# AdaLN transformer block: causal attention, then top-2 mixture of experts

A Trainium2 kernel in raw Bass, and a series of changes to it. Each change is traced through the code, then its result is given.

Eight batches of 512 tokens pass through a software pipeline. In step `t` of `timeline` the engines normalise and project batch `t + 2`, score batch `t + 1`, exponentiate batch `t`, project the attention output of batch `t - 1` and route batch `t - 2`. Each step is cut into `UB = 44` score units, and each compute engine runs its own copy of the step with its part of the work placed at fixed values of `s`. Queries and keys are split into three bf16 parts that travel through DRAM into `qrows` and `krows`, scores rotate over three PSUM banks, and routed rows are scattered to `slots`. After the pipeline, 16 half-expert passes (two for each of eight experts) run matmul, Gelu and matmul, and scatter their rows to `picks` for the final sum. Named semaphores with cumulative counts order all cross-engine work.

## The inputs

The reference program's inputs, by name, type and shape:

~~~text
L0_attn_x: float32 [8, 512, 128]
L0_attn_Q: float32 [128, 16, 8]
L0_attn_K: float32 [128, 16, 8]
L0_attn_V: float32 [128, 16, 8]
L0_attn_O: float32 [128, 128]
L0_ffn_Wr: float32 [128, 8]
L0_ffn_br: float32 [8]
L0_ffn_W1: float32 [8, 128, 512]
L0_ffn_b1: float32 [8, 512]
L0_ffn_W2: float32 [8, 512, 128]
L0_ffn_b2: float32 [8, 128]
L0_c: float32 [8, 128]
L0_wmod: float32 [128, 768]
~~~

## The kernel

This version passes the check below. Parts that the changes do not touch are left out, as marked.

~~~python
from contextlib import ExitStack
import concourse.bass as bass
from concourse import mybir
F32 = mybir.dt.float32
BF16 = mybir.dt.bfloat16
U32 = mybir.dt.uint32
ALU = mybir.AluOpType
ACT = mybir.ActivationFunctionType
AX = mybir.AxisListType
P = 128
B, T, C, H = 8, 512, 128, 16
D = C // H
NT = T // P
N = B * T
E = 8
FF = 512
NF = FF // P
CAP = N * 2 // E
ROW = C + 2
FAR = 1.0e6
NEG = -3.0e38
EPS = 1e-5
SCALE = float(D) ** 0.5
HALVES = 2
HH = H // HALVES
ORDER = [0, 2, 4, 6, 1, 3, 5, 7]
PARTS = 3
QROWS = PARTS * D
SROWS = 96
MROW = 96
UNITS = ([(0, p, 1) for p in range(8)] + [(1, p, 1) for p in range(8)]
         + [(2, p, 2) for p in range(0, 8, 2)] + [(3, p, 4) for p in range(0, 8, 4)])
UH = len(UNITS)
UB = HALVES * UH
GROUPS = [range(0, 4), range(4, 8), range(8, 12), range(12, 16), range(16, 20), range(20, 22)]
GB = HALVES * len(GROUPS)
AT = {7: 0, 11: 1, 15: 2, 19: 3, 21: 4, 3: 5}
SRING = 3
PRING = UH // 2
def width(kind):
    return T - P * kind
def group_of(u):
    return [n for n, g in enumerate(GROUPS) if u in g][0]
def sbank(s):
    return s % SRING if s < UB - UB % SRING else s - (UB - UB % SRING)
# ... lines 46 to 49 left out
def adaln_moe_kernel(nc, x, wq, wk, wv, wo, wr, br, w1, b1, w2, b2, cT, wmod, out):
    ctx = ExitStack()
    with ctx:
        def sb(name, shape, dt=F32):
            return ctx.enter_context(nc.sbuf_tensor(name, shape, dt))
        def sem(name):
            return ctx.enter_context(nc.semaphore(name))
        qd = nc.dram_tensor("q_parts_dram", [QROWS, H, T], BF16).ap()
        kd = nc.dram_tensor("k_parts_dram", [5 * D, H, T], BF16).ap()
        modd = nc.dram_tensor("mod_dram", [B, 4 * C], F32).ap()
        slots = nc.dram_tensor("slots_dram", [E * CAP, ROW], F32).ap()
        picks = nc.dram_tensor("picks_dram", [2 * N, C], F32).ap()
        xall = sb("xall", [P, B, NT, C])
        modB = sb("modB", [P, B, 4 * C])
        qrows = sb("qrows", [P, 2, H, T], BF16)
        krows = sb("krows", [P, 2, H, T], BF16)
        prob = sb("prob", [P, PRING, T])
        vpad = sb("vpad", [P, 2, NT, H, 32])
# ... lines 68 to 104 left out
        k32 = sb("k32", [P, T])
        qpart = sb("qpart", [P, PARTS, T], BF16)
        kpart = sb("kpart", [P, PARTS, T], BF16)
        vtmp = sb("vtmp", [P, NT, C])
        negmax = sb("negmax", [P, 2, 4, HH])
        negrest = sb("negrest", [P, 2, 4, HH])
        mparts = sb("mparts", [P, 2, 4, PARTS, HH], BF16)
        mT = sb("mT", [PARTS * HH, 2, T], BF16)
        oS = sb("oS", [P, 2, T])
        rsum = sb("rsum", [P, 2, 16, 2])
# ... lines 115 to 138 left out
        over = sb("over", [P, 2, NT])
        index = sb("index", [P, 2, 2, NT], U32)
        qf = qrows[:, :, :, :].rearrange("p a h t -> p (a h t)").bitcast(F32)
        kf = krows[:, :, :, :].rearrange("p a h t -> p (a h t)").bitcast(F32)
        hid = qf[:, 0:2 * NF * T].rearrange("p (a k t) -> p a k t", a=2, k=NF)
        slotT = qf[:, 4096:4096 + 2 * T].rearrange("p (a t) -> p a t", a=2)
# ... lines 145 to 148 left out
        gate = sb("gate", [P, 4, NT])
        dest = sb("dest", [P, 4, NT], U32)
        ps = ctx.enter_context(nc.psum_tensor("ps", [P, 8, T], F32))
        SB_, TB, OB, M0, M1 = 0, SRING, 5, 6, 7
# ... lines 153 to 157 left out
        q_mm k_mm v_mm q_copied k_copied v_copied q1 q2 q3 qr k1 k2 k3 kr v_placed
        qk_stored half0_loaded half1_loaded
        scored maxed n1 nr n2 nr2 n3 m_tr m_copied mrow0_in mrow1_in
        shifted expd masked pved o_copied o_tr o_rec o_norm oT_tr oT_copied proj_mm proj_ga x1_done
        s2_sum s2_cen s2_sq s2_var s2_v s2_rstd s2_norm h2_a h2_b rows_a rows_b h2T_tr h2T_copied logit_mm
        r_log r_top1 r_eq1 r_pick1 r_best1 r_hot1 r_log2 r_top2 r_eq2 r_pick2 r_best2 r_hot2 r_sel
        g_gap g_exp g_den g_one g_two id_set rank_mm r_rank r_carry r_slot r_prod r_prod2 r_myrank r_myslot
        r_over r_index scattered id_next
        w_in0 w_in1 slot_in0 slot_in1 slot_tr slot_T hid_mm hid_done y_mm y_add y_done gate_done dest_done picked0 picked1
        two_sum two_gb x2_done out_done""".split()
        S = {n: sem(n) for n in names}
        two_in = [sem(f"two_in{b}") for b in range(B)]
        block = ctx.enter_context(nc.Block())
        def begun(b):
            return not isinstance(b, int) or 0 <= b < B
        def earlier(b, back=1):
            return not isinstance(b, int) or b >= back
        def timeline(eng, step):
            for t in range(-2, B + 2):
                step(t, t % 2)
        @block.sync
        def _(sp):
            sp.dma_start(xall[:, 0], x[0].rearrange("(j p) c -> p j c", p=P)).then_inc(S["x0_in"], 16)
            sp.dma_start(cT_sb[:, :], cT).then_inc(S["mod_w_in"], 16)
            sp.dma_start(wmod_sb, wmod).then_inc(S["mod_w_in"], 16)
            sp.dma_start(wq_sb[:, :], wq).then_inc(S["wqkv_in"], 16)
            sp.dma_start(wk_sb[:, :], wk).then_inc(S["wqkv_in"], 16)
            sp.dma_start(wv_sb[:, :], wv).then_inc(S["wqkv_in"], 16)
            sp.dma_start(xall[:, 1:B], x[1:B].rearrange("b (j p) c -> p b j c", p=P)).then_inc(S["x_in"], 16)
            sp.dma_start(wo_sb[:, :], wo).then_inc(S["wo_in"], 16)
            sp.dma_start(wr_sb[:, :], wr).then_inc(S["route_w_in"], 16)
            sp.dma_start(br_sb[:, :], br.partition_broadcast(P)).then_inc(S["route_w_in"], 16)
            sp.dma_start(b1_sb[:, :], b1).then_inc(S["b_in"], 16)
            sp.dma_start(b2_sb[:, :, :], b2.partition_broadcast(P)).then_inc(S["b_in"], 16)
            sp.wait_ge(S["mod_out"], 3)
            sp.dma_start(modd, mrow).then_inc(S["mod_stored"], 16)
            sp.wait_ge(S["mod_stored"], 16)
# ... lines 195 to 200 left out
            def load_rows(b, par, half):
                heads = slice(half * HH, (half + 1) * HH)
                done = S["half0_loaded" if half == 0 else "half1_loaded"]
                for j in range(PARTS):
                    r = slice(j * QROWS, (j + 1) * QROWS)
                    sp.dma_start(qrows[r, par, heads], qd[:, heads]).then_inc(done, 16)
                    sp.dma_start(krows[r, par, heads], kd[j * D:j * D + QROWS, heads]).then_inc(done, 16)
            def load_maxima(b, par, half):
                heads = slice(half * HH, (half + 1) * HH)
                sp.wait_ge(S["m_copied"], 2 * b + half + 1)
                for i in range(PARTS):
                    sp.dma_start(qrows[MROW + i:MROW + i + 1, par, heads],
                                 mT[i * HH:(i + 1) * HH, half]).then_inc(S[f"mrow{half}_in"], 16)
            def step(t, u):
                prep, att = t + 2, t
                if begun(att):
                    load_maxima(att, u, 1)
                if begun(prep):
                    if earlier(prep):
                        sp.wait_ge(S["half0_loaded"], 96 * prep)
                        sp.wait_ge(S["half1_loaded"], 96 * prep)
                    sp.wait_ge(S["q3"], prep + 1)
                    sp.dma_start(qd.rearrange("(a d) h t -> (d h) a t", a=PARTS), qpart[:, :, :])\
                      .then_inc(S["qk_stored"], 16)
                    sp.wait_ge(S["k3"], prep + 1)
                    sp.dma_start(kd[0:QROWS].rearrange("(a d) h t -> (d h) a t", a=PARTS), kpart[:, :, :])\
                      .then_inc(S["qk_stored"], 16)
                    sp.dma_start(kd[QROWS:5 * D].rearrange("(a d) h t -> (d h) a t", a=2), kpart[:, 0:2, :])\
                      .then_inc(S["qk_stored"], 16)
                    sp.wait_ge(S["qk_stored"], 48 * (prep + 1))
                    if not earlier(prep, 2):
                        sp.wait_ge(S[f"cleared{u}"], 1)
                    if begun(att):
                        sp.wait_ge(S["shifted"], UB * att + UH)
                    load_rows(prep, u, 0)
                if begun(t + 1):
                    load_maxima(t + 1, 1 - u, 0)
                if begun(prep):
                    if begun(att):
                        sp.wait_ge(S["shifted"], UB * att + UB)
                    load_rows(prep, u, 1)
            timeline(sp, step)
            def load_slots(n, q, e):
                if earlier(n, 2):
# ... lines 245 to 256 left out
            for n in range(4):
                load_slots(n, n, n // 2)
            with sp.Fori(1, E // 2) as i:
                for q in range(4):
                    if q % 2 == 0:
# ... lines 262 to 266 left out
            for b in range(B):
                for k in range(2):
                    sp.dma_start(two[:, b, k], pv[b, k]).then_inc(two_in[b], 16)
            with sp.Fori(0, B) as b:
                sp.wait_ge(S["x2_done"], b + 1)
                sp.dma_start(out[b].rearrange("(j p) c -> p j c", p=P), xall[:, b]).then_inc(S["out_done"], 16)
            sp.wait_ge(S["out_done"], 16 * B)
        @block.tensor
        def _(pe):
# ... lines 276 to 287 left out
            pe.wait_ge(S["mod_row"], 1)
            def prepare(b, u, s):
                if s == 11:
                    pe.wait_ge(S["s1_norm"], b + 1)
                    if begun(b - 2):
                        pe.wait_ge(S["m_copied"], 2 * b - 2)
                    elif earlier(b):
                        pe.wait_ge(S["v_copied"], b)
                    for j in range(NT):
                        last = nc.tensor.transpose(ps[:, M1, j * P:(j + 1) * P], l1[:, j, :], ident[:, :])
                    last.then_inc(S["s1_tr"], 1)
                if s == 14:
                    pe.wait_ge(S["h1_ready"], b + 1)
                    mm(ps[:, M1, :], wq_sb[:, :], h1T[:, :], start=True, stop=True).then_inc(S["q_mm"], 1)
                if s == 17:
                    pe.wait_ge(S["q_copied"], b + 1)
                    mm(ps[:, M1, :], wk_sb[:, :], h1T[:, :], start=True, stop=True).then_inc(S["k_mm"], 1)
                if s == 20:
                    pe.wait_ge(S["k_copied"], b + 1)
                    for j in range(NT):
                        last = mm(ps[:, M1, j * P:(j + 1) * P], h1T[:, j * P:(j + 1) * P], wv_sb[:, :],
                                  start=True, stop=True)
                    last.then_inc(S["v_mm"], 1)
            def maxima_T(b, half):
                pe.wait_ge(S["n3"], 2 * b + half + 1)
                for j in range(NT):
                    last = nc.tensor.transpose(m1b[0:PARTS * HH, j * P:(j + 1) * P],
                                               mparts[:, half, j].rearrange("p a h -> p (a h)"), identb[:, :])
                last.then_inc(S["m_tr"], 1)
            def score(b, u, s):
# ... lines 318 to 326 left out
                for i in range(nh):
                    h = half * HH + pos + i
                    mm(bank[:, i * w:(i + 1) * w], qrows[0:SROWS, u, h, qb * P:(qb + 1) * P],
                       krows[0:SROWS, u, h, 0:w], start=(i == 0), stop=False, skip_group_check=True)
                diag = bank[:, 0:nh * w].rearrange("p (n w) -> p n w", n=nh)[:, :, qb * P:w]
                mm(diag, identb[:, :], mask[:, 0:nh, :], start=False, stop=True,
# ... lines 333 to 407 left out
            def route(b, u, s):
                if s == 15:
                    pe.wait_ge(S["r_sel"], b + 1)
                    pe.wait_ge(S["r_log"], b + 1)
                    if begun(b + 1):
                        pe.wait_ge(S["oT_copied"], b + 2)
                    for j in range(NT + 1):
                        reg = ps[:, M0, j * E:(j + 1) * E]
                        for k in range(j):
                            last = mm(reg, onesb[:, :], sel[:, k, :], start=(k == 0), stop=(j == NT and k == j - 1))
                        if j < NT:
                            last = mm(reg, upper[:, :], sel[:, j, :], start=(j == 0), stop=True)
                    last.then_inc(S["rank_mm"], 1)
            def step(t, u):
                for s in range(UB):
                    if begun(t + 2):
                        prepare(t + 2, u, s)
                    if begun(t - 1):
                        output(t - 1, 1 - u, s)
                    if begun(t - 2):
                        route(t - 2, u, s)
                    if s == 5 and begun(t):
                        pe.wait_ge(S["m_copied"], 2 * t + 1)
                        maxima_T(t, 1)
                    if s == 28 and begun(t):
                        if begun(t - 1):
                            pe.wait_ge(S["proj_ga"], t)
                        sums_T(t, 0)
                    if s == 30 and begun(t + 1):
                        if begun(t + 2):
                            pe.wait_ge(S["v_copied"], t + 3)
                        else:
                            pe.wait_ge(S["m_copied"], 2 * t + 2)
                        maxima_T(t + 1, 0)
                    if begun(t + 1):
                        score(t + 1, 1 - u, s)
                    if begun(t):
                        shifted(t, u, s)
                    half, v = divmod(s, UH)
                    if v in AT:
                        g = AT[v]
                        if g < 5 and begun(t):
                            values(t, u, half, g)
                        if g == 5 and half == 1 and begun(t):
                            values(t, u, 0, g)
                        if g == 5 and half == 0 and begun(t - 1):
                            values(t - 1, 1 - u, 1, g)
            timeline(pe, step)
            def up(n, q, pair):
                if q % 2 == 0:
# ... lines 458 to 487 left out
            for n in range(4):
                up(n + 1, (n + 1) % 4, (n + 1) // 4)
                slots_T(n + 2, (n + 2) % 4, (n + 2) // 2)
                down(n, n, n // 2)
            with pe.Fori(1, E // 2 - 1) as i:
                for q in range(4):
                    up(4 * i + q + 1, (q + 1) % 4, i + (q + 1) // 4)
# ... lines 495 to 503 left out
        def _(act):
# ... lines 505 to 509 left out
            act.wait_ge(S["mod_T"], 2)
            def prepare(b, u, s):
                if s == 3:
                    act.wait_ge(S["s1_cen"], b + 1)
                    if earlier(b):
                        act.wait_ge(S["s1_var"], b)
                    fn(l1q[:, :, :], l1[:, :, :], ACT.Square).then_inc(S["s1_sq"], 1)
                if s == 12:
                    act.wait_ge(S["s1_tr"], b + 1)
                    fn(h1T[:, :], ps[:, M1, :], ACT.Identity, bias=saT[:, bass.ds(b, 1)],
                       scale=caT[:, bass.ds(b, 1)]).then_inc(S["h1_ready"], 1)
                if s == 15:
                    act.wait_ge(S["q_mm"], b + 1)
                    if earlier(b):
                        act.wait_ge(S["q3"], b)
                    fn(q32[:, :], ps[:, M1, :], ACT.Copy).then_inc(S["q_copied"], 1)
                if s == 18:
                    act.wait_ge(S["k_mm"], b + 1)
                    if earlier(b):
                        act.wait_ge(S["k3"], b)
                    fn(k32[:, :], ps[:, M1, :], ACT.Copy).then_inc(S["k_copied"], 1)
                if s == 21:
                    act.wait_ge(S["v_mm"], b + 1)
                    if earlier(b):
                        act.wait_ge(S["v_placed"], b)
                    fn(vtmp[:, :, :], ps[:, M1, :].rearrange("p (j c) -> p j c", j=NT), ACT.Copy)\
                        .then_inc(S["v_copied"], 1)
            def copy_maxima(b, half):
                act.wait_ge(S["m_tr"], 2 * b + half + 1)
                if earlier(b):
                    act.wait_ge(S[f"mrow{half}_in"], 48 * b)
                fn(mT[:, half, :], m1b[0:PARTS * HH, 0:T], ACT.Copy).then_inc(S["m_copied"], 1)
            def exps(b, u, s):
                half, (kind, pos, nh) = s // UH, UNITS[s % UH]
                w = nh * width(kind)
                if s == 0 and not earlier(b):
                    act.wait_ge(S["mod_stored"], 16)
                act.wait_ge(S["shifted"], UB * b + s + 1)
# ... lines 548 to 550 left out
                elif earlier(b):
                    act.wait_ge(S["pved"], GB * (b - 1) + len(GROUPS) + group_of((v + UB) % UH) + 1)
                fn(prob[:, s % PRING, 0:w], ps[:, TB + s % 2, 0:w], ACT.Exp, scale=SCALE)\
                    .then_inc(S["expd"], 1)
            def copy_sums(b, half):
# ... lines 556 to 582 left out
            def route(b, u, s):
                if s == 10:
                    act.wait_ge(S["g_gap"], b + 1)
                    if earlier(b):
                        act.wait_ge(S["g_two"], b)
                    fn(gexp[:, :], gap[:, :], ACT.Exp).then_inc(S["g_exp"], 1)
            def step(t, u):
                for s in range(UB):
                    if begun(t):
                        exps(t, u, s)
                    if begun(t + 2):
                        prepare(t + 2, u, s)
                    if begun(t - 1):
                        output(t - 1, 1 - u, s)
                    if begun(t - 2):
                        route(t - 2, u, s)
                    if s == 6 and begun(t):
                        copy_maxima(t, 1)
                    if s == 26 and begun(t):
                        copy_sums(t, 0)
                    if s == 31 and begun(t + 1):
                        copy_maxima(t + 1, 0)
            timeline(act, step)
            def gelu(n, q, e):
                if not earlier(n):
                    act.wait_ge(S["b_in"], 32)
                if earlier(n, 2):
                    act.wait_ge(S["y_mm"], n - 1)
                for k in range(NF):
                    act.wait_ge(S["hid_mm"], NF * n + k + 1)
                    fn(hid[:, q % 2, k, :], ps[:, k, :], ACT.Gelu,
                       bias=b1_sb[:, bass.ds(NF * e + k, 1)]).then_inc(S["hid_done"], 1)
            for n in range(2 * E):
                gelu(n, n % 4, n // 2)
        @block.vector
        def _(dve):
            tt, ts, red = nc.vector.tensor_tensor, nc.vector.tensor_scalar, nc.vector.tensor_reduce
            stt, cp = nc.vector.scalar_tensor_tensor, nc.vector.tensor_copy
            dve.wait_ge(S["c_exp"], 1)
            ts(csig[:, :], csig[:, :], 1.0, None, ALU.add).then_inc(S["c_one"], 1)
            dve.wait_ge(S["c_one"], 1)
            nc.vector.reciprocal(csig[:, :], csig[:, :]).then_inc(S["c_rec"], 1)
            dve.wait_ge(S["c_rec"], 1)
            dve.wait_ge(S["mod_w_in"], 32)
            tt(csilu[:, :], csig[:, :], cT_sb[:, :], ALU.mult).then_inc(S["c_silu"], 1)
            dve.wait_ge(S["modT_mm"], 1)
            cp(saT[:, :], ps[:, M0, 0:B]).then_inc(S["mod_T"], 1)
            ts(caT[:, :], ps[:, M0, B:2 * B], 1.0, None, ALU.add).then_inc(S["mod_T"], 1)
            dve.wait_ge(S["mod_row"], 1)
            ts(msgn, mrow, 0.0, 2.0, ALU.is_ge, ALU.mult).then_inc(S["mod_sgn"], 1)
            dve.wait_ge(S["mod_sgn"], 1)
            ts(msgn, msgn, 1.0, None, ALU.subtract).then_inc(S["mod_sgn1"], 1)
# ... lines 635 to 641 left out
            ts(mrow[:, 2 * C:3 * C], mrow[:, 2 * C:3 * C], 1.0, None, ALU.add).then_inc(S["mod_out"], 1)
            nc.vector.memset(carry[:, :], 0.0).then_inc(S["carry0"], 1)
            dve.wait_ge(S["carry0"], 1)
            dve.wait_ge(S["consts_b"], 2)
            def prepare(b, u, s):
                if s == 0:
                    if isinstance(b, int) and b < 2:
                        dve.wait_ge(S["x_in" if b else "x0_in"], 16)
                    if earlier(b):
                        dve.wait_ge(S["s1_cen"], b)
                    red(l1s[:, 0, :], xall[:, b], AX.X, ALU.add).then_inc(S["s1_sum"], 1)
                if s == 2:
                    dve.wait_ge(S["s1_sum"], b + 1)
                    if earlier(b):
                        dve.wait_ge(S["s1_tr"], b)
                    stt(l1[:, :, :], l1s[:, 0, :].unsqueeze(2).to_broadcast([P, NT, C]), -1.0 / C, xall[:, b],
                        ALU.mult, ALU.add).then_inc(S["s1_cen"], 1)
                if s == 5:
                    dve.wait_ge(S["s1_sq"], b + 1)
                    if earlier(b):
                        dve.wait_ge(S["s1_v"], b)
                    red(l1s[:, 1, :], l1q[:, :, :], AX.X, ALU.add).then_inc(S["s1_var"], 1)
                if s == 9:
                    dve.wait_ge(S["s1_rstd"], b + 1)
                    tt(l1[:, :, :], l1[:, :, :], l1s[:, 3, :].unsqueeze(2).to_broadcast([P, NT, C]), ALU.mult)\
                        .then_inc(S["s1_norm"], 1)
                for (z, z32, part, s1) in (("q", q32, qpart, 16), ("k", k32, kpart, 20)):
                    if s == s1:
                        dve.wait_ge(S[z + "_copied"], b + 1)
                        if earlier(b):
                            dve.wait_ge(S["qk_stored"], 48 * b)
                        cp(part[:, 0, :], z32[:, :]).then_inc(S[z + "1"], 1)
                    if s == s1 + 3:
                        dve.wait_ge(S[z + "r"], b + 1)
                        cp(part[:, 1, :], z32[:, :]).then_inc(S[z + "2"], 1)
            def maximum(b, s):
                half, (kind, pos, nh) = s // UH, UNITS[s % UH]
                w = width(kind)
                dve.wait_ge(S["scored"], UB * b + s + 1)
                if s % UH == 0 and earlier(b):
                    dve.wait_ge(S["nr"], 2 * b + half - 1)
                red(negmax[:, half, NT - 1 - kind, pos:pos + nh],
                    ps[:, SB_ + sbank(s), 0:nh * w].rearrange("p (n w) -> p n w", n=nh),
                    AX.X, ALU.max, negate=True).then_inc(S["maxed"], 1)
            def split_maxima(b, half, n):
                z = 2 * b + half
                def part(i):
                    return mparts[:, half, :, i, :]
                if n == 0:
                    dve.wait_ge(S["maxed"], UB * b + UH * (half + 1))
                    if earlier(b):
                        dve.wait_ge(S["m_tr"], z - 1)
                    cp(part(0), negmax[:, half]).then_inc(S["n1"], 1)
                if n == 1:
                    dve.wait_ge(S["n1"], z + 1)
                    tt(negrest[:, half], negmax[:, half], part(0), ALU.subtract).then_inc(S["nr"], 1)
                if n == 2:
                    dve.wait_ge(S["nr"], z + 1)
                    cp(part(1), negrest[:, half]).then_inc(S["n2"], 1)
                if n == 3:
                    dve.wait_ge(S["n2"], z + 1)
                    tt(part(2), negrest[:, half], part(1), ALU.subtract).then_inc(S["n3"], 1)
            def normalise(b, half, n):
                z = 2 * b + half
                sums = ps[:, M0, :].rearrange("p (x c) -> p x c", c=32)
                if n == 0:
                    dve.wait_ge(S["o_tr"], z + 1)
                    if earlier(b):
                        dve.wait_ge(S["o_norm"], 2 * z - 2)
                    nc.vector.reciprocal(rsum[:, half], sums[:, :, D:2 * D + 2:D + 1]).then_inc(S["o_rec"], 1)
                else:
                    dve.wait_ge(S["o_rec"], z + 1)
                    if earlier(b):
                        dve.wait_ge(S["oT_tr"], b)
                    i = n - 1
                    dst = on[:, :, half * 64:half * 64 + 64].rearrange("p j (g c) -> p j g c", g=4)
                    src = sums.rearrange("p (j g) c -> p j g c", g=4)
                    rs = rsum[:, half].rearrange("p (j g) i -> p j g i", g=4)
                    tt(dst[:, :, :, D * i:D * i + D], src[:, :, :, (D + 1) * i:(D + 1) * i + D],
                       rs[:, :, :, i:i + 1].to_broadcast([P, NT, 4, D]), ALU.mult).then_inc(S["o_norm"], 1)
            def output(b, u, s):
                if s in (8, 9, 10):
                    normalise(b, 1, s - 8)
                if s == 21:
                    dve.wait_ge(S["proj_mm"], b + 1)
# ... lines 727 to 752 left out
            def over_experts(v):
                return v.unsqueeze(2).to_broadcast([P, NT, E])
            def over_tiles(v):
                return v.unsqueeze(1).to_broadcast([P, NT, E])
            def route(b, u, s):
# ... lines 758 to 789 left out
                    stt(lg2[:, :, :], hot[:, 0], NEG, lg[:, :, :], ALU.mult, ALU.add).then_inc(S["r_log2"], 1)
                if s == 8:
                    dve.wait_ge(S["r_top2"], b + 1)
                    if earlier(b):
                        dve.wait_ge(S["g_exp"], b)
                    tt(gap[:, :], top[:, 1, :], top[:, 0, :], ALU.subtract).then_inc(S["g_gap"], 1)
                if s == 12:
                    dve.wait_ge(S["r_hot2"], b + 1)
                    if earlier(b):
                        dve.wait_ge(S["rank_mm"], b)
                    tt(sel[:, :, :], hot[:, 0], hot[:, 1], ALU.add).then_inc(S["r_sel"], 1)
                    dve.wait_ge(S["g_exp"], b + 1)
                    ts(gden[:, :], gexp[:, :], 1.0, None, ALU.add).then_inc(S["g_den"], 1)
                if s == 14:
                    dve.wait_ge(S["g_den"], b + 1)
                    if earlier(b):
                        dve.wait_ge(S["scattered"], 16 * 2 * NT * b)
                    nc.vector.reciprocal(rows[:, u, 0, :, C], gden[:, :]).then_inc(S["g_one"], 1)
                if s == 15:
                    dve.wait_ge(S["g_one"], b + 1)
                    tt(rows[:, u, 1, :, C], gexp[:, :], rows[:, u, 0, :, C], ALU.mult).then_inc(S["g_two"], 1)
                if s == 17:
                    dve.wait_ge(S["rank_mm"], b + 1)
                    if earlier(b):
                        dve.wait_ge(S["r_prod"], b)
                        dve.wait_ge(S["r_carry"], b)
                    tt(rank[:, :, :], ps[:, M0, 0:NT * E].rearrange("p (j e) -> p j e", j=NT),
                       over_tiles(carry[:, :]), ALU.add).then_inc(S["r_rank"], 1)
                    dve.wait_ge(S["r_rank"], b + 1)
                    tt(carry[:, :], ps[:, M0, NT * E:(NT + 1) * E], carry[:, :], ALU.add)\
                        .then_inc(S["r_carry"], 1)
                if s == 18:
                    dve.wait_ge(S["r_rank"], b + 1)
                    if earlier(b):
                        dve.wait_ge(S["r_prod2"], b)
                    tt(slot[:, :, :], rank[:, :, :], over_tiles(eoff[:, :]), ALU.add).then_inc(S["r_slot"], 1)
                if s == 19:
                    if earlier(b):
                        dve.wait_ge(S["r_myrank"], b)
                        dve.wait_ge(S["r_myslot"], b)
                    dve.wait_ge(S["r_hot2"], b + 1)
                    for k in range(2):
                        last = tt(prod[:, k], hot[:, k], rank[:, :, :], ALU.mult)
                    last.then_inc(S["r_prod"], 1)
                if s == 20:
                    dve.wait_ge(S["r_slot"], b + 1)
                    for k in range(2):
                        last = tt(prod2[:, k], hot[:, k], slot[:, :, :], ALU.mult)
                    last.then_inc(S["r_prod2"], 1)
                if s == 21:
# ... lines 840 to 844 left out
                    dve.wait_ge(S["r_prod2"], b + 1)
                    if earlier(b):
                        dve.wait_ge(S["r_index"], b)
                    red(myslot[:, :, :], prod2[:, :, :, :], AX.X, ALU.add).then_inc(S["r_myslot"], 1)
                if s == 23:
                    dve.wait_ge(S["r_myrank"], b + 1)
                    ts(over[:, :, :], myrank[:, :, :], float(CAP), FAR, ALU.is_ge, ALU.mult).then_inc(S["r_over"], 1)
                if s == 24:
                    dve.wait_ge(S["r_over"], b + 1)
                    dve.wait_ge(S["r_myslot"], b + 1)
                    if earlier(b):
                        dve.wait_ge(S["scattered"], 16 * 2 * NT * b)
                    tt(index[:, u], myslot[:, :, :], over[:, :, :], ALU.add).then_inc(S["r_index"], 1)
            def step(t, u):
                for s in range(UB):
                    if isinstance(t, int) and t == -2 and s in (10, 26):
                        z = s // 26
                        nc.vector.memset(qrows[64:P, z].bitcast(U32), 0).then_inc(S[f"clear{z}"], 1)
                    if isinstance(t, int) and t == -2 and s in (30, 43):
                        z = s // 43
                        dve.wait_ge(S[f"clear{z}"], 2)
                        nc.vector.memset(krows[MROW:MROW + PARTS, z, :, :], 1.0).then_inc(S[f"cleared{z}"], 1)
                    if begun(t + 1):
                        maximum(t + 1, s)
                    if s < 4 and begun(t):
                        split_maxima(t, 1, s)
                    if 23 <= s < 27 and begun(t + 1):
                        split_maxima(t + 1, 0, s - 23)
                    if begun(t - 2):
                        route(t - 2, u, s)
                    if begun(t + 2):
                        prepare(t + 2, u, s)
                    if begun(t - 1):
                        output(t - 1, 1 - u, s)
                    if s in (30, 31, 33) and begun(t):
                        normalise(t, 0, (30, 31, 33).index(s))
            timeline(dve, step)
            def slots_copy(n, q, e):
                dve.wait_ge(S["slot_tr"], n + 1)
                if earlier(n, 2):
                    dve.wait_ge(S["hid_mm"], NF * (n - 1))
                cp(slotT[:, q % 2, :], ps[:, 6, :]).then_inc(S["slot_T"], 1)
                if earlier(n, 4):
                    dve.wait_ge(S[f"picked{q % 2}"], 16 * NT * (e - 1))
                    dve.wait_ge(S["y_done"], n - 3)
                cp(gate[:, q, :], slotin[:, q % 2, :, C]).then_inc(S["gate_done"], 1)
                cp(dest[:, q, :], slotin[:, q % 2, :, C + 1]).then_inc(S["dest_done"], 1)
            def finish(n, q, e):
                dve.wait_ge(S["y_mm"], n + 1)
                if earlier(n):
                    dve.wait_ge(S["y_done"], n)
                tt(ysum, ps[:, 4 + q % 2, :].rearrange("p (j c) -> p j c", j=NT),
                   b2_sb[:, bass.ds(e, 1), :].to_broadcast([P, NT, C]), ALU.add).then_inc(S["y_add"], 1)
                dve.wait_ge(S["y_add"], n + 1)
# ... lines 899 to 906 left out
            for n in range(4):
                slots_copy(n + 2, (n + 2) % 4, (n + 2) // 2)
                finish(n, n, n // 2)
            with dve.Fori(1, E // 2 - 1) as i:
                for q in range(4):
                    slots_copy(4 * i + q + 2, (q + 2) % 4, 2 * i + (q + 2) // 2)
# ... lines 913 to 924 left out
        def _(pool):
            sel_, tt, ts = nc.gpsimd.affine_select, nc.gpsimd.tensor_tensor, nc.gpsimd.tensor_scalar
            ms = nc.gpsimd.memset
            ms(ident[:, :], 0.0).then_inc(S["ident0"], 1)
            ms(identb[:, :], 0.0).then_inc(S["ident0"], 1)
            ms(mask[:, :, :], 0.0).then_inc(S["ident0"], 1)
            ms(upper[:, :], 1.0).then_inc(S["ident0"], 1)
            ms(empty[:, :], 0.0).then_inc(S["ident0"], 1)
            ms(onesb[:, :], 1.0).then_inc(S["consts"], 1)
            ms(vhalf[:, :], -0.5).then_inc(S["consts"], 1)
            ms(zeros[:, :], 0.0).then_inc(S["consts"], 1)
            pool.wait_ge(S["ident0"], 5)
            ms(empty[:, C + 1:C + 2], FAR).then_inc(S["consts"], 1)
            sel_(out=ident[:, :], in_=ident[:, :], compare_op=ALU.not_equal, fill=1.0, base=0,
                 pattern=[[-1, P]], channel_multiplier=1).then_inc(S["consts"], 1)
            sel_(out=identb[:, :], in_=identb[:, :], compare_op=ALU.not_equal, fill=1.0, base=0,
                 pattern=[[-1, P]], channel_multiplier=1).then_inc(S["consts"], 1)
            sel_(out=mask[:, :, :], in_=mask[:, :, :], compare_op=ALU.is_ge, fill=NEG, base=0,
                 pattern=[[0, 4], [-1, P]], channel_multiplier=1).then_inc(S["consts"], 1)
            sel_(out=upper[:, :], in_=upper[:, :], compare_op=ALU.is_gt, fill=0.0, base=0,
                 pattern=[[1, P]], channel_multiplier=-1).then_inc(S["consts"], 1)
            nc.gpsimd.iota(erev[:, :], [[-1, E]], base=E, channel_multiplier=0,
                           allow_small_or_imprecise_dtypes=True).then_inc(S["consts_b"], 1)
            nc.gpsimd.iota(eoff[:, :], [[CAP, E]], base=0, channel_multiplier=0,
                           allow_small_or_imprecise_dtypes=True).then_inc(S["consts_b"], 1)
            nc.gpsimd.iota(tokid[:, :, :], [[N, 2], [P, NT]], base=0, channel_multiplier=1,
                           allow_small_or_imprecise_dtypes=True).then_inc(S["id_next"], 1)
            def clear(z):
                ms(krows[:, z].bitcast(U32), 0).then_inc(S[f"clear{z}"], 1)
            def clear_values():
                ms(vpad[:, :, :, :, :], 0.0).then_inc(S["vclear"], 1)
                pool.wait_ge(S["vclear"], 1)
                vslot = vpad[:, :, :, :, :].rearrange("p a j (x i) c -> p (a j x) i c", i=2)
                for i in range(2):
                    ms(vslot[:, :, i, (D + 1) * i + D], 1.0).then_inc(S["vones"], 1)
            def prepare(b, u, s):
                if s == 6:
                    pool.wait_ge(S["s1_var"], b + 1)
                    ts(l1s[:, 2, :], l1s[:, 1, :], 1.0 / C, EPS, ALU.mult, ALU.add).then_inc(S["s1_v"], 1)
                if s == 7:
                    pool.wait_ge(S["s1_v"], b + 1)
                    if earlier(b):
                        pool.wait_ge(S["s1_norm"], b)
                    tt(l1s[:, 3, :], l1s[:, 2, :], vhalf[:, :], ALU.pow).then_inc(S["s1_rstd"], 1)
                for (z, z32, part, s1) in (("q", q32, qpart, 17), ("k", k32, kpart, 21)):
                    if s == s1:
                        pool.wait_ge(S[z + "1"], b + 1)
                        tt(z32[:, :], z32[:, :], part[:, 0, :], ALU.subtract).then_inc(S[z + "r"], 1)
                    if s == s1 + 3:
                        pool.wait_ge(S[z + "2"], b + 1)
                        if earlier(b):
                            pool.wait_ge(S["qk_stored"], 48 * b)
                        tt(part[:, 2, :], z32[:, :], part[:, 1, :], ALU.subtract).then_inc(S[z + "3"], 1)
# ... lines 978 to 1021 left out
            def route(b, u, s):
                if s == 12:
                    pool.wait_ge(S["id_next"], b + 1)
                    if earlier(b):
                        pool.wait_ge(S["scattered"], 16 * 2 * NT * b)
                    nc.gpsimd.tensor_copy(rows[:, u, :, :, C + 1], tokid[:, :, :]).then_inc(S["id_set"], 1)
                if s == 14:
                    pool.wait_ge(S["id_set"], b + 1)
                    ts(tokid[:, :, :], tokid[:, :, :], float(T), None, ALU.add).then_inc(S["id_next"], 1)
                if s == 26:
                    pool.wait_ge(S["r_index"], b + 1)
                    pool.wait_ge(S["g_two"], b + 1)
                    pool.wait_ge(S["rows_b"], b + 1)
                    pool.wait_ge(S["prefilled"], 32)
                if s >= 26 and s < 42 and s % 2 == 0:
                    k, j = divmod((s - 26) // 2, NT)
                    pool.indirect_dma_start(slots, bass.IndirectOffsetOnAxis(index[:, u, k, j:j + 1], 0),
                                            rows[:, u, k, j, :], None, bounds_check=E * CAP - 1,
                                            oob_is_err=False).then_inc(S["scattered"], 16)
            def step(t, u):
                for s in range(UB):
                    if isinstance(t, int) and t == -2:
                        if s == 8:
                            clear(0)
                        if s == 26:
                            clear_values()
                            clear(1)
                    if begun(t):
                        causal(t, s)
                    if s == 5 and begun(t + 1):
                        place_values(t + 1, 1 - u)
                    if begun(t + 2):
                        prepare(t + 2, u, s)
                    if begun(t - 1):
                        output(t - 1, 1 - u, s)
                    if begun(t - 2):
                        route(t - 2, u, s)
            timeline(pool, step)
            def send(n, q):
                pool.wait_ge(S["y_done"], n + 1)
                for j in range(NT):
                    pool.indirect_dma_start(picks, bass.IndirectOffsetOnAxis(dest[:, q, j:j + 1], 0),
                                            yout[:, q % 2, j, :], None, bounds_check=2 * N - 1,
                                            oob_is_err=False).then_inc(S[f"picked{q % 2}"], 16)
            for n in range(2 * E):
                send(n, n % 4)
            with pool.Fori(0, B) as b:
                pool.wait_ge(S["two_gb"], b + 1)
                tt(xall[:, b], xall[:, b], two[:, b, 0], ALU.add).then_inc(S["x2_done"], 1)
def kernel(L0_attn_x, L0_attn_Q, L0_attn_K, L0_attn_V, L0_attn_O, L0_ffn_Wr, L0_ffn_br, L0_ffn_W1,
           L0_ffn_b1, L0_ffn_W2, L0_ffn_b2, L0_c, L0_wmod):
    import numpy as np
    import concourse.bacc as bacc
    from concourse.bass_utils import run_bass_kernel_spmd
    heads = [half * HH + h for half in range(HALVES) for h in ORDER]
    def by_position(w):
        return np.asarray(w)[:, heads, :].transpose(0, 2, 1).reshape(C, C)
    arrays = {
        "x": L0_attn_x,
        "wq": by_position(L0_attn_Q),
        "wk": by_position(L0_attn_K),
        "wv": np.asarray(L0_attn_V).reshape(C, C),
        "wo": L0_attn_O,
        "wr": L0_ffn_Wr,
# ... lines 1086 to 1095 left out
    aps = [nc.dram_tensor(n, a.shape, mybir.dt.from_np(a.dtype), kind="ExternalInput").ap()
           for n, a in arrays.items()]
    out = nc.dram_tensor("out_0", (B, T, C), F32, kind="ExternalOutput").ap()
# ... lines 1099 to 1102 left out
~~~

## The check

Each version is built for the chip and then run in the instruction-level simulator with its race detector on. The run must end, and the outputs must be finite and agree with the reference within bounds. A version can fail by a data race (a PSUM bank conflict among them), a semaphore race, a deadlock, NaN or inf, wrong values, a read of memory that it has not written, or a refusal by the build. The simulator fills memory that was never written with NaN and refuses most reads of bytes that still belong to an earlier tile.

## Change 1, to the kernel above

~~~diff
--- before.py
+++ after.py
@@ -20,7 +20,7 @@
 FAR = 1.0e6
 NEG = -3.0e38
 EPS = 1e-5
-SCALE = float(D) ** 0.5
+SCALE = float(D) ** -0.5
 HALVES = 2
 HH = H // HALVES
 ORDER = [0, 2, 4, 6, 1, 3, 5, 7]
@@ -612,8 +612,11 @@
                     act.wait_ge(S["hid_mm"], NF * n + k + 1)
                     fn(hid[:, q % 2, k, :], ps[:, k, :], ACT.Gelu,
                        bias=b1_sb[:, bass.ds(NF * e + k, 1)]).then_inc(S["hid_done"], 1)
-            for n in range(2 * E):
-                gelu(n, n % 4, n // 2)
+            for n in range(4):
+                gelu(n, n, n // 2)
+            with act.Fori(1, E // 2) as i:
+                for q in range(4):
+                    gelu(4 * i + q, q, 2 * i + q // 2)
         @block.vector
         def _(dve):
             tt, ts, red = nc.vector.tensor_tensor, nc.vector.tensor_scalar, nc.vector.tensor_reduce
@@ -860,10 +863,6 @@
                     if isinstance(t, int) and t == -2 and s in (10, 26):
                         z = s // 26
                         nc.vector.memset(qrows[64:P, z].bitcast(U32), 0).then_inc(S[f"clear{z}"], 1)
-                    if isinstance(t, int) and t == -2 and s in (30, 43):
-                        z = s // 43
-                        dve.wait_ge(S[f"clear{z}"], 2)
-                        nc.vector.memset(krows[MROW:MROW + PARTS, z, :, :], 1.0).then_inc(S[f"cleared{z}"], 1)
                     if begun(t + 1):
                         maximum(t + 1, s)
                     if s < 4 and begun(t):
@@ -950,7 +949,9 @@
             nc.gpsimd.iota(tokid[:, :, :], [[N, 2], [P, NT]], base=0, channel_multiplier=1,
                            allow_small_or_imprecise_dtypes=True).then_inc(S["id_next"], 1)
             def clear(z):
-                ms(krows[:, z].bitcast(U32), 0).then_inc(S[f"clear{z}"], 1)
+                ms(krows[64:P, z].bitcast(U32), 0).then_inc(S[f"clear{z}"], 1)
+                pool.wait_ge(S[f"clear{z}"], 2)
+                ms(krows[MROW:MROW + PARTS, z, :, :], 1.0).then_inc(S[f"cleared{z}"], 1)
             def clear_values():
                 ms(vpad[:, :, :, :, :], 0.0).then_inc(S["vclear"], 1)
                 pool.wait_ge(S["vclear"], 1)
@@ -1063,8 +1064,9 @@
                     pool.indirect_dma_start(picks, bass.IndirectOffsetOnAxis(dest[:, q, j:j + 1], 0),
                                             yout[:, q % 2, j, :], None, bounds_check=2 * N - 1,
                                             oob_is_err=False).then_inc(S[f"picked{q % 2}"], 16)
-            for n in range(2 * E):
-                send(n, n % 4)
+            with pool.Fori(0, E // 2) as i:
+                for q in range(4):
+                    send(4 * i + q, q)
             with pool.Fori(0, B) as b:
                 pool.wait_ge(S["two_gb"], b + 1)
                 tt(xall[:, b], xall[:, b], two[:, b, 0], ALU.add).then_inc(S["x2_done"], 1)
~~~

The change sets `SCALE` to `D ** -0.5`, narrows the `krows` clear to partitions 64 up, moves the ones memset to the Pool engine, and rolls the `gelu` and `send` loops. Two things are to be checked: whether every `krows` row that is read has been loaded or set after its clear, and whether the `Exp` in `exps` applies the reference's softmax scale.

`load_rows` fills rows 0 to 71 (three blocks of `QROWS`, which is 24), `score` reads `krows[0:SROWS]`, rows 72 to 95 keep the clear's zeros, and rows 96 to 98 get ones after `pool.wait_ge(S[f"clear{z}"], 2)`. SP awaits `cleared{u}` before loading, so every row has contents. The narrowed clear's place on the Pool queue is what fails.

In step -2 only `prepare` has begun. At s = 7 Pool issues the `ALU.pow` into `l1s[:, 3, :]` over 128 partitions, core 4 writing 64 to 79. The next instruction, at s = 8, is `ms(krows[64:P, z].bitcast(U32), 0)`, with no Pool wait on `s1_rstd` between. Core k serves partitions 16k to 16k + 15 of an instruction; counted from this one's start at partition 64, its first sixteen, 64 to 79, fall to core 0. The Trainium skill's GPSIMD Engine Reference says a core starts the next instruction once its own share is done. Two cores can thus write the same sixteen partitions at the same time, which the race detector counts as a data race although `l1s` and `krows` are different tensors.

`SCALE` also becomes 8 ** -0.5, about 0.354, where the kernel that passes has 2.83, so the softmax is wrong. The first `exps` belongs to t = 0, so the race is met first.

Verdict: it fails with a data race.

Result: the version failed with a data race.

~~~text
RaceCondition: Serialization hazard (Pool instruction with Q7 core 4 writing SBUF partitions 64-79 then Pool instruction with Q7 core 0 writing SBUF partitions 64-79): the earlier instruction is Pool instruction #23 and engine Pool is only synchronized with Pool instructions through #22 when the current instruction issues; two Q7 cores both reading, or both writing, the same 16 SBUF partitions at the same time can corrupt data and hang the Pool engine (seen on trn2 hardware). Make the Pool engine wait for the earlier instruction's completion before it issues the current one.
Earlier instruction:
I-7959 :  PL TensorTensor wait:S[s1_v]>=1 out=[dt.float32@ln1_sum_set+12:[[16, 128], [1, 4]]] in=[dt.float32@ln1_sum_set+8:[[16, 128], [1, 4]], dt.float32@vhalf_set:[[4, 128], [1, 4]]] op=AluOpType.pow  update:S[s1_rstd]++1
Current instruction:
[cut]
~~~

## Change 2, to the kernel above

~~~diff
--- before.py
+++ after.py
@@ -1063,8 +1063,9 @@
                     pool.indirect_dma_start(picks, bass.IndirectOffsetOnAxis(dest[:, q, j:j + 1], 0),
                                             yout[:, q % 2, j, :], None, bounds_check=2 * N - 1,
                                             oob_is_err=False).then_inc(S[f"picked{q % 2}"], 16)
-            for n in range(2 * E):
-                send(n, n % 4)
+            with pool.Fori(0, E // 2) as i:
+                for q in range(4):
+                    send(4 * i + q, q)
             with pool.Fori(0, B) as b:
                 pool.wait_ge(S["two_gb"], b + 1)
                 tt(xall[:, b], xall[:, b], two[:, b, 0], ALU.add).then_inc(S["x2_done"], 1)
~~~

The change replaces the Pool engine's unrolled sequence of `send` calls with a hardware loop of `E // 2` iterations, each of which issues four sends. Two things are to be checked: whether `4 * i + q` gives each `y_done` wait the count of its own `n`, and whether the static `q` selects the same `dest` slot, `yout` half and `picked` semaphore as `n % 4` did.

`send` waits with `pool.wait_ge(S["y_done"], n + 1)`. The loop runs i = 0 to 3, since `E // 2` is 4, and each pass issues q = 0 to 3, so `4 * i + q` takes the values 0 to 15 in ascending order. Those are the 16 values of `range(2 * E)`. The waits ask for `y_done` counts 1 to 16; i = 2 with q = 3 gives n = 11 and a wait for 12. Each wait keeps the count of its own pass.

Since 4i is a multiple of four, (4i + q) % 4 is q. At n = 11 the static 3 selects `dest[:, 3, j:j + 1]`, `yout[:, 1, j, :]` and `picked1`, which is what 11 % 4 selects. Every send adds 4 × 16 = 64 to its semaphore, and each parity has eight sends, 512 in all.

`slots_copy` waits for `16 * NT * (e - 1)` on the same parity before it overwrites `dest[:, q, :]`. For n = 11 that is 64 × 4, which the sends n = 1, 3, 5 and 7 supply, and send 7 was the last to read slot 3. Indices and counts agree throughout.

Verdict: it passes the check.

Result: the version passed the check.

## Change 3, to the kernel above

~~~diff
--- before.py
+++ after.py
@@ -173,7 +173,12 @@
         def earlier(b, back=1):
             return not isinstance(b, int) or b >= back
         def timeline(eng, step):
-            for t in range(-2, B + 2):
+            for t in range(-2, 2):
+                step(t, t % 2)
+            with eng.Fori(0, 2) as i:
+                for u in range(2):
+                    step(2 * i + 2 + u, u)
+            for t in range(6, B + 2):
                 step(t, t % 2)
         @block.sync
         def _(sp):
~~~

The change makes `timeline` unroll steps -2 to 1, run steps 2 to 5 in a hardware loop on each engine, and unroll the remaining steps. Two things are to be checked: whether the waits that `begun` and `earlier` admit for a symbolic index can be met on the loop's first pass, `route` of batch 0 included, and whether the static `u` matches the parity of every step.

Inside the loop t is 2 to 5. `begun` answers True for a symbolic index; the batches it is asked about run from t - 2 = 0 to t + 2 = 7, all within the eight real ones, so integers would give the same answer. `earlier` also answers True, and integers agree for `prepare` (4 to 7), the attention work (2 to 6) and `output` of batches 2 to 4.

`route` of batch 0, at t = 2, is an exception: its `earlier(b)` waits are now issued. Those printed scale with b, such as `dve.wait_ge(S["g_exp"], b)`, `act.wait_ge(S["g_two"], b)` and `16 * 2 * NT * b` on `scattered`, so each asks for 0 and is met at once. Tensor's `oT_copied` wait for `b + 2` = 2 is one that integer b = 0 also admits, because batch 1 exists.

The loop calls `step(2 * i + 2 + u, u)`. As 2i + 2 is even, t has the parity of u: steps 2, 3, 4, 5 receive 0, 1, 0, 1. The unrolled ranges cover -2 to 1 and 6 to 9 with `t % 2`, so all twelve steps run once, in order, with the right buffer halves.

Verdict: it passes the check.

Result: the version passed the check.
